# A change to a kernel

A Trainium2 kernel in raw Bass. Each change is traced through the code before it is run; then its result is given, and at the end why.

## The inputs

From the reference program:

~~~python
kernel_name = 'mk_xattn_ffn_d2_seqx_r8_8b9961'
~~~

The reference program's inputs, by name, type and shape:

~~~text
x: float32 [32, 64, 512]
ctx_4096: float32 [32, 64, 512]
mask_1x1xSxS2_ff0: float32 [1, 1, 64, 64]
L0_xattn_Wq_w: float32 [512, 512]
L0_xattn_Wq_b: float32 [512]
L0_xattn_Wk_w: float32 [512, 512]
L0_xattn_Wk_b: float32 [512]
L0_xattn_fn_w: float32 [512]
L0_xattn_qn_w: float32 [512]
L0_xattn_kn_w: float32 [512]
L0_ffn_c1_w: float32 [16, 512]
L0_ffn_c2_w: float32 [1792, 16]
L0_ffn_w1: float32 [1792, 512]
L0_ffn_w2t: float32 [1792, 512]
L1_xattn_Wq: float32 [4096, 512]
L1_xattn_Wk: float32 [1024, 512]
L1_xattn_Wv: float32 [1024, 512]
L1_xattn_Wo: float32 [512, 4096]
L1_xattn_q_norm_w: float32 [128]
L1_xattn_k_norm_w: float32 [128]
L1_ffn_weight: float32 [512, 512]
L1_ffn_bias: float32 [512]
L1_ffn_centroids: float32 [64, 512]
L1_ffn_assignments: int32 [512]
~~~

## The kernel

This version passes the check below. Parts that the changes do not touch are left out, as marked.

~~~python
from contextlib import ExitStack
import numpy as np
import concourse.bass as bass
from concourse import mybir
F32 = mybir.dt.float32
F32R = mybir.dt.float32r
BF16 = mybir.dt.bfloat16
F16 = mybir.dt.float16
I32 = mybir.dt.int32
ALU = mybir.AluOpType
ACT = mybir.ActivationFunctionType
AX = mybir.AxisListType
P = 128
D = 512
KD = D // P
ROWS = 2048
S = 64
CHUNK = 512
TPC = CHUNK // P
NCH = ROWS // CHUNK
NT = ROWS // P
# ... lines 22 to 31 left out
HD = 128
G = H // KVH
NCL = 64
LN_EPS = 1e-5
L0_EPS = 1e-6
L1_EPS = 1e-5
OFF = -3e38
SHARED = KD * G * HD + KD * 2 * HD + G * D + KD * CHUNK
# ... lines 40 to 50 left out
def split_mm(pe, out, a_hi, a_lo, b_hi, b_lo, first, last):
    pe.matmul(out, a_hi, b_hi, start=first, stop=False)
    pe.matmul(out, a_lo, b_hi, start=False, stop=False)
    return pe.matmul(out, a_hi, b_lo, start=False, stop=last)
class Prep:
    def __init__(self, nc, ctx, mem):
        self.m = mem
        sem = lambda n: ctx.enter_context(nc.semaphore(n))
        self.var = sem("ln_var_steps")
        self.rstd, self.shift, self.norm, self.ps = sem("ln_rstd"), sem("ln_shift"), sem("ln_norm"), sem("xT_ps")
        self.hi, self.lo = sem("xT_hi_done"), sem("xT_lo_done")
    def dve_stats(self, dve, p, cn, tiles=range(TPC)):
# ... lines 63 to 75 left out
        dve.tensor_scalar(m.ln_ve[:, :], m.ln_mv[:, :, 1], LN_EPS, ACT_UP ** -2, ALU.add, ALU.mult).then_inc(self.var, 1)
    def pool_rstd(self, pool, p):
        m = self.m
        pool.wait_ge(self.var, 3 * p + 3)
        pool.tensor_tensor(m.ln_rs[:, :], m.ln_ve[:, :], m.neg_half[:, 0:TPC], ALU.pow).then_inc(self.rstd, 1)
        pool.wait_ge(self.rstd, p + 1)
        pool.tensor_tensor(m.ln_sh[:, :], m.ln_nm[:, :], m.ln_rs[:, :], ALU.mult).then_inc(self.shift, 1)
    def dve_norm(self, dve, p, cn):
        m = self.m
        dve.wait_ge(self.rstd, p + 1)
        for t in range(TPC):
            ins = dve.tensor_scalar(m.xln[:, t, :], m.x[:, bass.ts(cn * TPC + t, D)], m.ln_mv[:, t, 0:1],
                                    m.ln_rs[:, t:t + 1], ALU.subtract, ALU.mult)
        ins.then_inc(self.norm, 1)
    def act_norm(self, act, p, cn):
        m = self.m
        act.wait_ge(self.shift, p + 1)
        act.wait_ge(self.ps, p * KD)
        for t in range(TPC):
            ins = act.activation(m.xln[:, t, :], m.x[:, bass.ts(cn * TPC + t, D)], ACT.Identity, bias=m.ln_sh[:, t:t + 1],
                                 scale=m.ln_rs[:, t:t + 1])
        ins.then_inc(self.norm, 1)
    def pe_transpose(self, pe, p, banks, ks=range(KD)):
        m = self.m
        pe.wait_ge(self.norm, p + 1)
        for k in ks:
            for t in range(TPC):
                ins = pe.transpose(banks[k][:, t * P:(t + 1) * P], m.xln[:, t, k * P:(k + 1) * P], m.ident[:, :])
            ins.then_inc(self.ps, 1)
    def act_hi(self, act, p, banks, xT_hi, ks=range(KD)):
        for k in ks:
            act.wait_ge(self.ps, p * KD + k + 1)
            act.copy(xT_hi[:, k, :], banks[k][:, :]).then_inc(self.hi, 1)
    def dve_lo(self, dve, p, banks, xT_hi, xT_lo, ks=range(KD)):
        for k in ks:
            dve.wait_ge(self.hi, p * KD + k + 1)
            dve.tensor_tensor(xT_lo[:, k, :], banks[k][:, :], xT_hi[:, k, :], ALU.subtract).then_inc(self.lo, 1)
    def wait_ready(self, pe, p, k=KD - 1):
        pe.wait_ge(self.lo, p * KD + k + 1)
class Mem:
    pass
def persistent(nc, ctx):
    m = Mem()
    sb = lambda n, s, d=F32: ctx.enter_context(nc.sbuf_tensor(n, s, d))
    m.x = sb("x_res", [P, NT * D])
    m.xT_hi, m.xT_lo = sb("xT_hi", [P, KD, CHUNK], F16), sb("xT_lo", [P, KD, CHUNK], F16)
    m.shared = sb("shared", [P, SHARED])
    m.xln = sb("xln", [P, TPC, D])
    m.ident = sb("ident", [P, P])
    m.ones = sb("ones", [P, 1])
    m.neg_half = sb("neg_half", [P, TPC * G])
    m.ln_st, m.ln_mv = sb("ln_st", [P, TPC, 6]), sb("ln_mv", [P, TPC, 2])
    m.ln_ve, m.ln_rs = sb("ln_ve", [P, TPC]), sb("ln_rs", [P, TPC])
    m.ln_nm, m.ln_sh = sb("ln_nm", [P, TPC]), sb("ln_sh", [P, TPC])
# ... lines 130 to 134 left out
    m.bank = [ctx.enter_context(nc.psum_tensor(f"bank{i}", [P, 512], F32)) for i in range(8)]
    return m
def stage_l0_attention(nc, m, prep, fw, a):
    with ExitStack() as ctx:
        sb = lambda n, s, d=F32: ctx.enter_context(nc.sbuf_tensor("a0_" + n, s, d))
        a0_sems = []
# ... lines 141 to 147 stand in the diff
                 for n in range(2)]
        w_hi = [sb(f"w{n}_hi", [P, KD, D], F32R) for n in "qk"]
        w_lo = [sb(f"w{n}_lo", [P, KD, D], F32R) for n in "qk"]
        w1_raw = [m.shared[:, n * W1P:(n + 1) * W1P] for n in range(2)]
        bq, bk, fnw, wqk = (m.shared[:, 2 * W1P + n * D:2 * W1P + (n + 1) * D] for n in range(4))
        craw = m.shared[:, 2 * W1P + 4 * D:2 * W1P + 6 * D]
        w1_part, w1_pow, w1_scale = sb("w1_part", [P, 4]), sb("w1_pow", [P, 2]), sb("w1_scale", [P, 2])
# ... lines 155 to 183 stand in the diff
        s_wmx, s_wmT, s_w1s = sem("w1_max_steps"), sem("w1_max_ps"), sem("w1_scaled")
        c1_raw = fw.c1_raw[:, :, :].rearrange("p k f -> p (k f)")
# ... lines 186 to 191 stand in the diff
        x_rows, c_rows = a.x.rearrange("(n p) d -> n p d", p=P), a.ctx.rearrange("(n p) d -> n p d", p=P)
        def run(body, tail=None):
            def go(eng):
                body(0, first=True)
                for n in range(1, NT - 2):
                    body(n)
                body(NT - 2, ahead=False)
                body(NT - 1, ahead=False, project=False)
                if tail:
                    tail(NT - 1)
            return go
        @block.sync
        def _(sp):
# ... lines 205 to 219 stand in the diff
            sp.wait_ge(wl_ok, 2 * KD)
            sp.wait_ge(c_zero, 2)
# ... lines 222 to 229 stand in the diff
            pool.memset(m.ident[:, :], 0.0).then_inc(ident_ok, 1)
            pool.memset(m.neg_half[:, :], -0.5).then_inc(half_ok, 1)
            pool.wait_ge(ident_ok, 1)
            pool.affine_select(out=m.ident[:, :], in_=m.ident[:, :], compare_op=ALU.not_equal, fill=1.0, base=0,
                               pattern=[[-1, P]], channel_multiplier=1).then_inc(ident_ok, 1)
            pool.memset(m.ones[:, :], 1.0).then_inc(half_ok, 1)
            pool.memset(fw.c1_raw[:, :, :], 0.0).then_inc(c_zero, 1)
# ... lines 237 to 279 stand in the diff
                pool.wait_ge(cl_ok, 1)
                pool.tensor_tensor(fw.c2st[64:96, :], fw.c2_raw[64:96, :], fw.c2st[64:96, :], ALU.subtract).then_inc(cl_ok, 1)
                pool.wait_ge(cl_ok, 2)
# ... lines 283 to 307 stand in the diff
                act.wait_ge(s_kT, n + 1)
                act.copy(kT_hi[:, :, :], blk(bkT)).then_inc(s_kTh, 1)
            def load_w1(n, p):
# ... lines 311 to 315 left out
            def split_w1(s):
# ... lines 317 to 319 left out
                act.wait_ge(w1_in[p % 2], 16 * (p // 2 + 3))
                act.activation(w1_piece(s), w1_piece(s), ACT.Copy, scale=w1_scale[:, 0:1]).then_inc(s_w1s, 1)
                act.wait_ge(s_w1s, s + 1)
# ... lines 323 to 344 stand in the diff
                    split_w1(SPLIT_AT[n])
                if project and not ahead:
                    act.activation(c1_raw, c1_raw, ACT.Copy, scale=w1_scale[:, 1:2]).then_inc(s_w1s, 1)
# ... lines 348 to 400 stand in the diff
                dve.wait_ge(s_kTh, n + 1)
                dve.tensor_tensor(kT_lo[:, :, :], blk(bkT), kT_hi[:, :, :], ALU.subtract).then_inc(s_kTl, 1)
            def attended(n):
                dve.wait_ge(s_att, n + 1)
                dve.wait_ge(s_rden, n + 1)
                xt = m.x[:, bass.ts(n, D)]
# ... lines 407 to 442 stand in the diff
                    w1_spread()
                if n == 5:
                    w1_scales()
# ... lines 446 to 456 left out
            def w1_scales():
                dve.wait_ge(s_wmT, 1)
                dve.tensor_reduce(w1_top[:, :], b_s[:, 2 * P:4 * P].rearrange("p (w n) -> p w n", w=2), AX.X, ALU.max)\
# ... lines 460 to 468 left out
                dve.tensor_scalar(fw.w1_out[:, :], w1_inv[:, 0:1], 1.0 / ACT_UP, None, ALU.mult).then_inc(s_wmx, 1)
                dve.reciprocal(w1_scale[:, :], w1_inv[:, :]).then_inc(s_wmx, 1)
            dve.memset(off[:, :], OFF).then_inc(off_ok, 1)
# ... lines 472 to 495 stand in the diff
        def _(pe):
            def rows_T(n):
                pe.wait_ge(s_xn, n + 1)
# ... lines 499 to 517 stand in the diff
                    ins = pe.transpose(bqT[:, k * P:(k + 1) * P], qb[:, k * P:(k + 1) * P], m.ident[:, :])
                ins.then_inc(s_qT, 1)
            def k_T(n):
                pe.wait_ge(s_kn, n + 1)
                for k in range(KD):
                    ins = pe.transpose(bkT[:, k * P:(k + 1) * P], kn[:, k * P:(k + 1) * P], m.ident[:, :])
                ins.then_inc(s_kT, 1)
            def attend(n):
                pe.wait_ge(s_pTl, n + 1)
                pe.wait_ge(s_fl, n + 1)
                pe.wait_ge(s_rden, n + 1)
                row = bass.ts(n % RING, D)
# ... lines 530 to 536 stand in the diff
                if n == 6:
                    pe.wait_ge(s_wmx, 8)
                for k in range(KD):
                    ins = split_mm(pe, b_s[:, 0:P], qT_hi[:, k, :], qT_lo[:, k, :], kT_hi[:, k, :], kT_lo[:, k, :],
# ... lines 541 to 543 left out
                    rows_T(n + 2)
                if not first:
# ... lines 546 to 551 stand in the diff
                    for w in range(2):
# ... lines 553 to 566 stand in the diff
            run(body, attend)(pe)
    return a0_sems
# ... lines 569 to 579 left out
def stage_sparse_ffn(nc, m, prep, fw, r, a):
    with ExitStack() as ctx:
        sb = lambda n, s, d=F32: ctx.enter_context(nc.sbuf_tensor("f0_" + n, s, d))
        sem = lambda n: ctx.enter_context(nc.semaphore("f0_" + n))
        bank = m.bank
        i_banks, h_banks, hT_banks, o_banks = bank[0:2], bank[2:4], bank[4:6], bank[6:8]
        low_bank = bank[7]
        prep_banks = [bank[0], bank[1], bank[4], bank[5]]
# ... lines 588 to 602 left out
        raw_in, wh_ok, wl_ok = [sem("raw0_in"), sem("raw1_in")], sem("w2_hi_ok"), sem("w2_ok")
# ... lines 604 to 611 left out
        def _(sp):
            for n in range(NP):
                if n >= 2:
                    sp.wait_ge(wl_ok, n - 1)
# ... lines 616 to 623 left out
        def _(pool):
# ... lines 625 to 633 left out
            def split_w2(n):
                cols = slice(n * PW, (n + 1) * PW)
                pool.wait_ge(wh_ok, n + 1)
                pool.tensor_tensor(w2_lo[:, cols], raw[n % 2], w2_hi[:, cols], ALU.subtract).then_inc(wl_ok, 1)
# ... lines 638 to 653 left out
        def _(act):
            def low_hi(c):
                act.wait_ge(s_low, c + 1)
                act.activation(low[:, :], low_bank[0:RK3, :], ACT.Copy, scale=LOW_DOWN).then_inc(s_lowh, 1)
# ... lines 658 to 662 left out
            def split_w2(n):
                act.wait_ge(raw_in[n % 2], 16 * (n // 2 + 1))
                act.copy(w2_hi[:, n * PW:(n + 1) * PW], raw[n % 2]).then_inc(wh_ok, 1)
# ... lines 666 to 680 left out
        def _(dve):
# ... lines 682 to 703 left out
            def hidden_lo(n, g):
                w = TG[g].stop - TG[g].start
                dve.wait_ge(s_hTh, n * NQ + g + 1)
                dve.tensor_tensor(hT_lo[:, TG[g], :], hT_banks[g % 2][:, 0:w * P].rearrange("p (j s) -> p j s", s=P),
                                  hT_hi[:, TG[g], :], ALU.subtract).then_inc(s_hTl, 1)
            def add_out(n, odd):
                dve.wait_ge(s_o, n + 1)
                xt = m.x[:, bass.ts(n, D)]
                dve.scalar_tensor_tensor(xt, o_banks[odd][:, :], fw.w1_out[:, :], xt, ALU.mult, ALU.add).then_inc(s_x, 1)
            def chunk(c, first=False):
                dve.wait_ge(s_lowh, c + 1)
                dve.scalar_tensor_tensor(low[32:64, :], low_bank[32:64, :], LOW_DOWN, low[32:64, :], ALU.mult,
                                         ALU.subtract).then_inc(s_lowl, 1)
# ... lines 717 to 749 left out
        def _(pe):
# ... lines 751 to 758 left out
            def out_rows(n, g, odd, free=True, split=False):
                pe.wait_ge(s_hTl, n * NQ + g + 1)
                if split:
                    pe.wait_ge(wl_ok, -(-TG[g].stop * D // PW))
# ... lines 763 to 820 left out
def stage_l1_attention_gated_ffn(nc, m, prep, r, a, done_sems):
    p0 = NCH
    with ExitStack() as ctx:
        sb = lambda n, s, d=F32: ctx.enter_context(nc.sbuf_tensor("a1_" + n, s, d))
        sem = lambda n: ctx.enter_context(nc.semaphore("a1_" + n))
        bank = m.bank
        NB = TPC * 2
        q_raw, kv_raw, o_raw = r.q, r.kv, r.o
        craw = [r.c, sb("craw", [P, KD, CHUNK])]
# ... lines 830 to 832 left out
        xT_hi = [m.xT_hi] + [sb(f"xT_hi{c}", [P, KD, CHUNK], F16) for c in range(1, NCH)]
        xT_lo = [m.xT_lo] + [sb(f"xT_lo{c}", [P, KD, CHUNK], F16) for c in range(1, NCH)]
        cT_hi = [sb(f"cT_hi{c}", [P, KD, CHUNK], F16) for c in range(NCH)]
        cT_lo = [sb(f"cT_lo{c}", [P, KD, CHUNK], F16) for c in range(NCH)]
        qT_hi, qT_lo = sb("qT_hi", [P, 2, NB, P], F16), sb("qT_lo", [P, 2, NB, P], F16)
        q2 = sb("q2", [P, 2, NB, P])
        v_hi, v_lo = ([sb(f"v_{w}{e}", [P, TPC, HD], F16) for e in range(2)] for w in ("hi", "lo"))
        kn = sb("kn", [P, TPC, HD])
# ... lines 841 to 846 left out
        kss, kve, krs = sb("kss", [P, TPC]), sb("kve", [P, TPC]), sb("krs", [P, TPC])
        qss, qve, qrs = sb("qss", [P, TPC * G]), sb("qve", [P, TPC * G]), sb("qrs", [P, TPC * G])
# ... lines 849 to 854 left out
        wqk = sb("wqk", [P, 1])
# ... lines 856 to 860 left out
        woh_ok, wol_ok, s_cTh, s_cTl = sem("wo_hi_ok"), sem("wo_ok"), sem("cT_hi_ok"), sem("cT_ok")
        s_kv, s_kvact, s_vl, s_kve, s_krs, s_kn = (sem("kv_ps"), sem("kv_act"), sem("v_ok"), sem("kve_ok"),
                                                   sem("krs_ok"), sem("kn_ok"))
        s_kT, s_kTh, s_kTl = sem("kT_ps"), sem("kT_hi_ok"), sem("kT_ok")
        s_q, s_qact, s_ql, s_qss, s_qve, s_qrs = (sem("q_ps"), sem("q_act"), sem("q_ok"), sem("qss_ps"),
                                                  sem("qve_ok"), sem("qrs_ok"))
# ... lines 867 to 886 left out
        bias, col_sel = craw[0][:, 0, :], craw[0][:, 1, :]
# ... lines 888 to 900 left out
        gw_in, cent_in, const_in, out_in = gsem("w_in"), gsem("cent_in"), gsem("const_in"), gsem("out_written")
# ... lines 902 to 916 left out
        prep_banks = [bank[2], bank[3], bank[0], bank[1]]
# ... lines 918 to 929 left out
        def _(sp):
            sp.dma_start(craw[1][:, :, :], a.ctxT[1]).then_inc(c_in[1], 16)
            sp.dma_start(mask[0:S, :], a.mask).then_inc(mask_in, 16)
            sp.dma_start(mask[S:P, :], a.mask).then_inc(mask_in, 16)
            sp.wait_ge(s_cTl, 1)
            sp.dma_start(craw[0][:, :, :], a.ctxT[2]).then_inc(c_in[0], 16)
# ... lines 936 to 941 left out
            sp.wait_ge(s_cTl, 2)
            sp.dma_start(craw[1][:, :, :], a.ctxT[3]).then_inc(c_in[1], 16)
            sp.wait_ge(s_cTl, 3)
            sp.dma_start(bias, a.l1_b.partition_broadcast(P)).then_inc(const_in, 16)
            sp.wait_ge(s_cTl, 4)
# ... lines 947 to 957 left out
            for n in range(NT):
                sp.wait_ge(s_out, n + 1)
                sp.dma_start(out_tiles[n], m.x[:, bass.ts(n, D)]).then_inc(out_in, 16)
            sp.wait_ge(out_in, 16 * NT)
        @block.gpsimd
        def _(pool):
            def add_mask(i, u):
                pool.wait_ge(s_sc, i * 2 + u + 1)
                pool.tensor_tensor(blocks(prob[u][:, :]), blocks(prob[u][:, :]),
                                   mask[:, :].unsqueeze(1).broadcast_to([P, NB, S]), ALU.add).then_inc(s_mk, 1)
            def normalise(i, u):
                pool.wait_ge(s_rden, i * 2 + u + 1)
                pool.tensor_tensor(blocks(prob[u][:, :]), blocks(prob[u][:, :]),
                                   rden[:, u * NB:(u + 1) * NB].unsqueeze(2).broadcast_to([P, NB, S]),
                                   ALU.mult).then_inc(s_p, 1)
            def roots(n):
                pool.wait_ge(s_kve, n + 1)
                pool.tensor_tensor(krs[:, :], kve[:, :], m.neg_half[:, 0:TPC], ALU.pow).then_inc(s_krs, 1)
                pool.wait_ge(s_qve, n + 1)
                pool.tensor_tensor(qrs[:, :], qve[:, :], m.neg_half[:, :], ALU.pow).then_inc(s_qrs, 1)
# ... lines 978 to 996 left out
            for n in range(NT):
                xt = m.x[:, bass.ts(n, D)]
                pool.wait_ge(s_t, n + 1)
                pool.wait_ge(s_b, n + 1)
                pool.tensor_tensor(xt, xt, gated[n % TPC], ALU.add).then_inc(s_out, 1)
        @block.scalar
        def _(act):
            def split_q(n):
                act.wait_ge(s_ws, n * 5 + 5)
                act.activation(wq_hi[:, :, :], q_raw, ACT.Copy, scale=wscale[:, 0:1]).then_inc(wqh_ok, 1)
# ... lines 1007 to 1012 left out
            def split_o(n):
                act.wait_ge(s_x, n * NCH * TPC + 1)
                act.activation(wo_hi[:, :, :], o_raw, ACT.Copy, scale=wscale[:, 3:4]).then_inc(woh_ok, 1)
            def split_ctx(c):
                act.wait_ge(s_cs, c * 5)
                act.activation(cT_hi[c][:, :, :], craw[c % 2][:, :, :], ACT.Copy, scale=cscale[:, c:c + 1]).then_inc(s_cTh, 1)
# ... lines 1019 to 1022 left out
            def keys_values(n, b, e):
# ... lines 1024 to 1026 left out
                for u in range(2):
                    ins = act.activation(kn[:, 2 * b + u, :], kv[:, u, 0:HD], ACT.Square, scale=KV_DOWN,
                                         accum_out=kss[:, 2 * b + u:2 * b + u + 1])
# ... lines 1030 to 1042 left out
            def gated_exps(c):
# ... lines 1044 to 1046 left out
                for t in range(TPC):
                    col = slice(c * TPC + t, c * TPC + t + 1)
                    ins = act.activation(ex[c % 2][:, t, :], logits_of(c)[:, t, :], ACT.Exp, scale=logit_inv[:, :],
                                         bias=gnm10[:, col], accum_out=gden[:, col])
# ... lines 1051 to 1125 left out
        def _(dve):
# ... lines 1127 to 1200 left out
            def add_out(c, i, t):
                dve.wait_ge(s_o, i * TPC + t + 1)
                xt = m.x[:, bass.ts(c * TPC + t, D)]
# ... lines 1204 to 1223 left out
            def key_squares(c, n):
                dve.tensor_scalar(kve[:, :], kss[:, :], 1.0 / HD, keps[:, c:c + 1], ALU.mult, ALU.add).then_inc(s_kve, 1)
# ... lines 1226 to 1282 left out
            def gated_split():
                dve.wait_ge(gwh_ok, 1)
                dve.scalar_tensor_tensor(gw_lo, gw_raw[:, :, :], gscale[:, 0:1], gw_hi, ALU.mult, ALU.subtract).then_inc(gwl_ok, 1)
                dve.wait_ge(gwh_ok, 2)
                dve.scalar_tensor_tensor(cent_lo, cent_raw, gscale[:, 1:2], cent_hi, ALU.mult, ALU.subtract).then_inc(gwl_ok, 1)
# ... lines 1288 to 1317 left out
            def gated_rows(n):
                _, _, dn = dense_tile(n)
                xt = m.x[:, bass.ts(n, D)]
# ... lines 1321 to 1325 left out
                dve.scalar_tensor_tensor(xt, bias, row_sel[:, n:n + 1], xt, ALU.mult, ALU.add).then_inc(s_b, 1)
            def body(c, g, fresh=False, ahead=True, more=True):
                i = g * NCH + c
                prepare = fresh and c < NCH - 2
                dve.wait_ge(s_qrs, i + 1)
# ... lines 1331 to 1441 left out
            for k in range(KD):
                dve.wait_ge(wqh_ok, k + 1)
                dve.scalar_tensor_tensor(wq_lo[:, k, :], q_raw[:, k, :], wscale[:, 0:1], wq_hi[:, k, :], ALU.mult,
                                         ALU.subtract).then_inc(wql_ok if k == KD - 1 else wq0_ok, 1)
# ... lines 1446 to 1452 left out
            dve.wait_ge(s_cTh, 1)
            dve.scalar_tensor_tensor(cT_lo[0][:, :, :], craw[0][:, :, :], wscale[:, 4:5], cT_hi[0][:, :, :], ALU.mult,
                                     ALU.subtract).then_inc(s_cTl, 1)
# ... lines 1456 to 1479 left out
            dve.tensor_tensor(bias, bias, col_sel, ALU.mult).then_inc(s_colsel, 1)
# ... lines 1481 to 1484 left out
        def _(pe):
# ... lines 1486 to 1490 left out
            def query(c, n, j, weights=None, fresh=None, first=False):
# ... lines 1492 to 1506 left out
                ins.then_inc(s_q, 1)
# ... lines 1508 to 1520 left out
            def query_squares_T(n, t, first=False):
# ... lines 1522 to 1527 left out
                ins.then_inc(s_qss, 1)
            def keys_T(n):
                pe.wait_ge(s_kn, n + 1)
# ... lines 1531 to 1533 left out
            def scores(i, u):
                if u == 0:
                    pe.wait_ge(s_kTl, i + 1)
                    pe.wait_ge(s_ql, (i + 1) * G)
                    pe.wait_ge(s_qve, i + 1)
# ... lines 1539 to 1590 left out
            def body(c, g, fresh=False, ahead=True, more=True):
# ... lines 1592 to 1597 left out
                if fresh:
                    pe.wait_ge(s_cm, (c + 1) * 2)
                    pe.transpose(cmax_bank[:, 0:P], cmax_b[:, :], m.ident[:, :]).then_inc(s_cmT, 1)
# ... lines 1601 to 1629 left out
                if more:
                    if fresh:
                        pe.wait_ge(s_cTl, c + 2)
# ... lines 1633 to 1657 left out
            pe.wait_ge(s_cTl, 1)
# ... lines 1659 to 1681 left out
def network(nc, a):
    with ExitStack() as ctx:
        m = persistent(nc, ctx)
        prep = Prep(nc, ctx, m)
        r = Mem()
        cut = [0, KD * G * HD, KD * (G + 2) * HD, KD * (G + 2) * HD + G * D, SHARED]
        r.q, r.kv, r.o, r.c = (m.shared[:, lo:hi].rearrange("p (k f) -> p k f", k=KD) for lo, hi in zip(cut, cut[1:]))
# ... lines 1689 to 1699 left out
def kernel(**inputs):
    import concourse.bacc as bacc
    from concourse.bass_utils import run_bass_kernel_spmd
    given = {n: np.asarray(v) for n, v in inputs.items()}
    def blocks(w, *lead):
        return w.reshape(*lead, -1, P, w.shape[-1]).swapaxes(-3, -2)
    ctx_rows = given["ctx_4096"].reshape(ROWS, D)
    wk = given["L1_xattn_Wk"].T.reshape(D, KVH, HD)
    wv = given["L1_xattn_Wv"].T.reshape(D, KVH, HD)
    laid = {
        "x": given["x"].reshape(ROWS, D),
# ... lines 1711 to 1716 stand in the diff
        "l0_bk": given["L0_xattn_Wk_b"],
        "l0_fnw": given["L0_xattn_fn_w"],
        "l0_qnw": given["L0_xattn_qn_w"],
        "l0_knw": given["L0_xattn_kn_w"],
        "c1": blocks(given["L0_ffn_c1_w"].T),
        "c2": given["L0_ffn_c2_w"].T,
        "w1": blocks(given["L0_ffn_w1"].T).reshape(P, KD * INTER),
        "w2": blocks(given["L0_ffn_w2t"]).reshape(P, NI * D),
        "l1_wq": blocks(given["L1_xattn_Wq"].T.reshape(D, KVH, G * HD).swapaxes(0, 1), KVH),
        "l1_wkv": blocks(np.concatenate([wk, wv], axis=2).swapaxes(0, 1), KVH),
        "l1_wo": blocks(given["L1_xattn_Wo"].T.reshape(KVH, G * HD, D), KVH),
        "l1_qnw": given["L1_xattn_q_norm_w"].reshape(HD, 1),
        "l1_knw": given["L1_xattn_k_norm_w"].reshape(HD, 1),
        "l1_w": blocks(given["L1_ffn_weight"].T),
        "l1_b": given["L1_ffn_bias"],
        "cent": blocks(given["L1_ffn_centroids"].T),
        "assign": given["L1_ffn_assignments"],
# ... lines 1734 to 1744 left out
~~~

## The check

Each version is built for the chip and then run in the instruction-level simulator with its race detector on. The run must end, and the outputs must be finite and agree with the reference within bounds. A version can fail by a data race, a semaphore race, a deadlock, NaN or inf, wrong values, a read of memory that it has not written, or a refusal by the build. The simulator fills memory that was never written with NaN and refuses most reads of bytes that still belong to an earlier tile. The race detector takes semaphore waits and drains, with what follows from them, as order. Queue order serves between TensorE's matmuls and transposes, except in the row-tile case below; on another engine it does not order a compute instruction's write after an earlier compute instruction's read, whatever the distance. It also counts as data races, when nothing orders them, two engines on one PSUM bank and 32-partition quadrant, reads included; two matmuls from different row tiles of one tiling mode into one bank and quadrant; and two Pool instructions in which different Q7 cores both read or both write the same 16 partitions, the cores being counted from each operand's start partition. A wait on an engine's compute instruction covers its earlier compute instructions. Most reads of SBUF or PSUM bytes last written under another tensor's name are refused, padding included.

## Change 1, to the kernel above

~~~diff
--- before.py
+++ after.py
@@ -141,7 +141,7 @@
         def sem(n):
             a0_sems.append(nc.alloc_semaphore("a0_" + n))
             return a0_sems[-1]
-        bq_bank, bk_bank, bxT, bcT, bqT, bkT, b_s, b_att = m.bank
+        bq_bank, bk_bank, bxT, b_prep, bqT, bkT, b_s, b_att = m.bank
         b_pT = b_s[:, P:2 * P]
         RING = 4
         w_raw = [m.x[:, (NT - 8 + 4 * n) * D:(NT - 4 + 4 * n) * D].rearrange("p (k f) -> p k f", k=KD)
@@ -155,29 +155,34 @@
         w1_max, w1_top, w1_inv = sb("w1_max", [P, 2]), sb("w1_top", [P, 2]), sb("w1_inv", [P, 2])
         off = sb("off", [P, P])
         xT4_hi, xT4_lo = sb("xT_hi", [P, KD, CHUNK], F32R), sb("xT_lo", [P, KD, CHUNK], F32R)
-        xn, cw, f, kn = (m.xln[:, n, :] for n in range(4))
+        xn, cw, kn = (sb(n, [P, D]) for n in ("xn", "cw", "kn"))
+        cT_raw = [sb(f"cT_raw{e}", [P, KD, P]) for e in range(2)]
+        fnw_T = sb("fnw_T", [P, KD])
         f_hi, f_lo = sb("f_hi", [P, RING * D], F32R), sb("f_lo", [P, RING * D], F32R)
         xT_hi, cT_hi, qT_hi, kT_hi = (xT4_hi[:, :, n * P:(n + 1) * P] for n in range(4))
         xT_lo, cT_lo, qT_lo, kT_lo = (xT4_lo[:, :, n * P:(n + 1) * P] for n in range(4))
-        qb, kb, qnw, sq = sb("qb", [P, D]), sb("kb", [P, D]), sb("qnw", [P, D]), sb("sq", [P, D])
+        qb, kb, qnw = sb("qb", [P, D]), sb("kb", [P, D]), kn
+        sq = m.shared[:, SHARED - D:SHARED]
         prob = sb("prob", [P, P])
         pT_hi, pT_lo = sb("pT_hi", [P, P], F32R), sb("pT_lo", [P, P], F32R)
         st, mv, ve, rs = sb("ln_st", [P, 6]), sb("ln_mv", [P, 2]), sb("ln_ve", [P, 1]), sb("ln_rs", [P, 1])
-        css, cve, crs = sb("css", [P, 1]), sb("cve", [P, 1]), sb("crs", [P, 1])
-        qkss, qkve, qkrs = sb("qkss", [P, 2]), sb("qkve", [P, 2]), sb("qkrs", [P, 2])
-        qrs = sb("qrs", [P, 1])
+        nm, sh = sb("ln_nm", [P, 1]), sb("ln_sh", [P, 1])
+        css, cve, crs4 = sb("css", [P, 1]), sb("cve", [P, 1]), sb("crs", [P, RING])
+        crs = lambda n: crs4[:, n % RING:n % RING + 1]
+        kss, kve, krs = sb("kss", [P, 1]), sb("kve", [P, 1]), sb("krs", [P, 1])
+        qss, qve, qrs = sb("qss", [P, 1]), sb("qve", [P, 1]), sb("qrs", [P, 1])
         nmx, den, rden = sb("nmx", [P, 1]), sb("den", [P, 1]), sb("rden", [P, 1])
         const_in, fnw_in, w_in, xc_in, w1_in = sem("const_in"), sem("fnw_in"), [sem("wq_in"), sem("wk_in")], sem("xc_in"), [sem("w1_in0"), sem("w1_in1")]
         ident_ok, off_ok, half_ok = sem("ident_steps"), sem("off_ok"), sem("half_ok")
         c_zero, c_in, ch_ok, cl_ok = sem("c_zero"), sem("c_in"), sem("c_hi_ok"), sem("c_ok")
         wh_ok, wl_ok, wqk_ok, w1h_ok, w1l_ok = sem("w_hi_ok"), sem("w_lo_ok"), sem("wqk_ok"), sem("w1_hi_ok"), sem("w1_ok")
-        s_ve, s_rs, s_xn = sem("ln_var_steps"), sem("ln_rs_ok"), sem("xn_ok")
+        s_ve, s_rs, s_sh, s_xn = sem("ln_var_steps"), sem("ln_rs_ok"), sem("ln_shift_ok"), sem("xn_ok")
         s_css, s_cve, s_crs, s_cw, s_f, s_fl = (sem("css_ok"), sem("cve_ok"), sem("crs_ok"), sem("cw_ok"), sem("f_ok"),
                                                 sem("f_lo_ok"))
-        s_xT, s_cT, s_xTh, s_cTh, s_cTl = sem("xT_ps"), sem("cT_ps"), sem("xT_hi_ok"), sem("cT_hi_ok"), sem("xcT_ok")
-        s_q, s_k, s_qb, s_kb, s_ss, s_qkve, s_qkrs, s_kn = (
-            sem("q_ps"), sem("k_ps"), sem("qb_ok"), sem("kb_ok"), sem("qkss_ok"), sem("qkve_ok"), sem("qkrs_ok"),
-            sem("kn_ok"))
+        s_xT, s_xTh, s_xTl, s_cTh, s_cTl = sem("xT_ps"), sem("xT_hi_ok"), sem("xT_ok"), sem("cT_hi_ok"), sem("cT_ok")
+        s_q, s_k, s_qb, s_kb = sem("q_ps"), sem("k_ps"), sem("qb_ok"), sem("kb_ok")
+        s_kss, s_kve, s_krs, s_kn, s_qss, s_qve, s_qrs = (sem("kss_ok"), sem("kve_ok"), sem("krs_ok"), sem("kn_ok"),
+                                                          sem("qss_ok"), sem("qve_ok"), sem("qrs_ok"))
         s_qT, s_kT, s_qTh, s_kTh, s_kTl = sem("qT_ps"), sem("kT_ps"), sem("qT_hi_ok"), sem("kT_hi_ok"), sem("qkT_ok")
         s_s, s_nmx, s_p, s_rden = sem("s_ps"), sem("scores_max_steps"), sem("prob_ok"), sem("rden_ok")
         s_pT, s_pTh, s_pTl, s_att, s_x = sem("pT_ps"), sem("pT_hi_ok"), sem("pT_ok"), sem("att_ps"), sem("x_ok")
@@ -186,6 +191,9 @@
         block = ctx.enter_context(nc.Block())
         MAX_AT = {n: n - 1 for n in range(1, 5)}
         SPLIT_AT = {n: n - 6 for n in range(6, 14)}
+        PREP_AT = NT - 6
+        PREP_K = {NT - 4 + k: k for k in range(KD)}
+        prep_banks = [b_prep] * KD
         LOAD_AT = {2: 2, 3: 3, 4: 0, 5: 1, 8: 2, 10: 3}
         w1_piece = lambda s: w1_raw[(s // 2) % 2][:, (s % 2) * (W1P // 2):(s % 2 + 1) * (W1P // 2)]
         blk = lambda bank: bank[:, :].rearrange("p (k s) -> p k s", k=KD)
@@ -205,15 +213,16 @@
             def load(n):
                 sp.dma_start(m.x[:, bass.ts(n, D)], x_rows[n]).then_inc(xc_in, 16)
                 sp.dma_start(craw[:, bass.ts(n % 2, D)], c_rows[n]).then_inc(xc_in, 16)
+                sp.dma_start(cT_raw[n % 2][:, :, :], a.l0_ctxT[n]).then_inc(xc_in, 16)
             load(0)
             sp.dma_start(fnw, a.l0_fnw.partition_broadcast(P)).then_inc(fnw_in, 16)
+            sp.dma_start(fnw_T[:, :], a.l0_fnwT).then_inc(fnw_in, 16)
+            sp.dma_start(w_raw[1], a.l0_wk).then_inc(w_in[1], 16)
             sp.dma_start(w_raw[0], a.l0_wq).then_inc(w_in[0], 16)
-            sp.dma_start(w_raw[1], a.l0_wk).then_inc(w_in[1], 16)
             sp.dma_start(bq, a.l0_bq.partition_broadcast(P)).then_inc(const_in, 16)
             sp.dma_start(bk, a.l0_bk.partition_broadcast(P)).then_inc(const_in, 16)
             sp.dma_start(qnw[:, :], a.l0_qnw.partition_broadcast(P)).then_inc(const_in, 16)
             sp.dma_start(wqk, a.l0_knw.partition_broadcast(P)).then_inc(const_in, 16)
-            sp.wait_ge(xc_in, 32)
             load(1)
             for n in range(2):
                 sp.dma_start(w1_raw[n], a.w1[:, n * W1P:(n + 1) * W1P]).then_inc(w1_in[n], 16)
@@ -222,8 +231,10 @@
             for n in range(3):
                 sp.dma_start(fw.c1_raw[:, :, 32 * n:32 * n + RANK], a.c1).then_inc(c_in, 16)
                 sp.dma_start(fw.c2_raw[32 * n:32 * n + RANK, :], a.c2).then_inc(c_in, 16)
-            with sp.Fori(2, NT) as n:
-                sp.wait_ge(s_f, n * 2)
+            for n in range(2, NT):
+                sp.wait_ge(s_f, (n - 1) * 2)
+                sp.wait_ge(s_cw, n - 1)
+                sp.wait_ge(s_cTl, n - 1)
                 load(n)
         @block.gpsimd
         def _(pool):
@@ -237,43 +248,65 @@
             pool.memset(fw.c2_raw[0:RK3, :], 0.0).then_inc(c_zero, 1)
             pool.wait_ge(half_ok, 2)
             pool.wait_ge(c_zero, 2)
-            pool.wait_ge(fnw_in, 16)
-            def normalise(n):
-                pool.wait_ge(xc_in, (n + 1) * 32)
-                pool.tensor_tensor(cw, craw[:, bass.ts(n % 2, D)], fnw, ALU.mult).then_inc(s_cw, 1)
+            pool.wait_ge(fnw_in, 32)
+            def weigh(n):
+                pool.wait_ge(xc_in, (n + 1) * 48)
+                if n:
+                    pool.wait_ge(s_fl, n)
+                pool.tensor_tensor(cw[:, :], craw[:, bass.ts(n % 2, D)], fnw, ALU.mult).then_inc(s_cw, 1)
+            def roots(n):
                 pool.wait_ge(s_ve, n * 3 + 3)
                 pool.tensor_tensor(rs[:, :], ve[:, :], m.neg_half[:, 0:1], ALU.pow).then_inc(s_rs, 1)
+                pool.wait_ge(s_rs, n + 1)
+                pool.tensor_tensor(sh[:, :], nm[:, :], rs[:, :], ALU.mult).then_inc(s_sh, 1)
                 pool.wait_ge(s_cve, n + 1)
-                pool.tensor_tensor(crs[:, :], cve[:, :], m.neg_half[:, 0:1], ALU.pow).then_inc(s_crs, 1)
+                pool.tensor_tensor(crs(n), cve[:, :], m.neg_half[:, 0:1], ALU.pow).then_inc(s_crs, 1)
             def features_lo(n):
                 pool.wait_ge(s_f, n * 2 + 2)
-                pool.tensor_tensor(f_lo[:, bass.ts(n % RING, D)], f, f_hi[:, bass.ts(n % RING, D)],
+                pool.tensor_tensor(f_lo[:, bass.ts(n % RING, D)], cw[:, :], f_hi[:, bass.ts(n % RING, D)],
                                    ALU.subtract).then_inc(s_fl, 1)
-            def project_qk(n):
-                pool.wait_ge(s_qkve, n + 1)
-                pool.tensor_tensor(qkrs[:, :], qkve[:, :], m.neg_half[:, 0:2], ALU.pow).then_inc(s_qkrs, 1)
+            def features_T(n):
+                pool.wait_ge(s_cTh, n + 1)
+                pool.tensor_tensor(cT_lo[:, :, :], cT_raw[n % 2][:, :, :], cT_hi[:, :, :], ALU.subtract).then_inc(s_cTl, 1)
+            def key_root(n):
+                pool.wait_ge(s_kve, n + 1)
+                pool.tensor_tensor(krs[:, :], kve[:, :], m.neg_half[:, 0:1], ALU.pow).then_inc(s_krs, 1)
+            def query_root(n):
+                pool.wait_ge(s_qve, n + 1)
+                pool.tensor_tensor(qrs[:, :], qve[:, :], m.neg_half[:, 0:1], ALU.pow).then_inc(s_qrs, 1)
             def body(n, first=False, ahead=True, project=True):
                 if ahead:
-                    normalise(n + 2)
+                    roots(n + 2)
+                if project:
+                    key_root(n + 1)
+                if ahead:
+                    features_lo(n + 2)
+                    features_T(n + 2)
+                if n == PREP_AT:
+                    prep.pool_rstd(pool, 0)
                 if n - 1 in SPLIT_AT:
                     split_w1(SPLIT_AT[n - 1])
                 if project:
-                    project_qk(n + 1)
-                if ahead:
-                    features_lo(n + 2)
-                elif project:
-                    prep.pool_rstd(pool, 0)
-                else:
+                    query_root(n + 1)
+                if n < NT - 3:
+                    weigh(n + 3)
+                if not project:
                     split_c1_c2()
             def split_w1(s):
                 cols = bass.ts(s, W1P // 2)
                 pool.wait_ge(w1h_ok, s + 1)
                 pool.tensor_tensor(fw.w1_lo[:, cols], w1_piece(s), fw.w1_hi[:, cols], ALU.subtract).then_inc(w1l_ok, 1)
-            normalise(0)
+            weigh(0)
+            roots(0)
+            features_T(0)
             features_lo(0)
-            normalise(1)
+            weigh(1)
+            roots(1)
             features_lo(1)
-            project_qk(0)
+            features_T(1)
+            key_root(0)
+            query_root(0)
+            weigh(2)
             def split_c1_c2():
                 pool.wait_ge(ch_ok, 2)
                 pool.tensor_tensor(fw.c1_lo[:, :, :], fw.c1_raw[:, :, :], fw.c1_hi[:, :, :], ALU.subtract).then_inc(cl_ok, 1)
@@ -283,25 +316,33 @@
             run(body)(pool)
         @block.scalar
         def _(act):
+            def squares_c(n):
+                act.wait_ge(xc_in, (n + 1) * 48)
+                act.activation(sq, craw[:, bass.ts(n % 2, D)], ACT.Square, accum_out=css[:, :]).then_inc(s_css, 1)
             def normalise(n):
-                act.wait_ge(xc_in, (n + 1) * 32)
-                act.activation(sq[:, :], craw[:, bass.ts(n % 2, D)], ACT.Square, accum_out=css[:, :]).then_inc(s_css, 1)
+                act.wait_ge(s_sh, n + 1)
+                act.activation(xn[:, :], m.x[:, bass.ts(n, D)], ACT.Identity, bias=sh[:, :], scale=rs[:, :]).then_inc(s_xn, 1)
+            def features(n):
                 act.wait_ge(s_cw, n + 1)
                 act.wait_ge(s_crs, n + 1)
-                act.activation(f, cw, ACT.Copy, scale=crs[:, :]).then_inc(s_f, 1)
-            def features_hi(n):
-                act.activation(f_hi[:, bass.ts(n % RING, D)], cw, ACT.Copy, scale=crs[:, :]).then_inc(s_f, 1)
+                if n >= RING:
+                    act.wait_ge(s_att, n - RING + 1)
+                act.activation(f_hi[:, bass.ts(n % RING, D)], cw[:, :], ACT.Copy, scale=crs(n)).then_inc(s_f, 1)
+                act.activation(cw[:, :], cw[:, :], ACT.Copy, scale=crs(n)).then_inc(s_f, 1)
             def rows_T(n):
                 act.wait_ge(s_xT, n + 1)
                 act.copy(xT_hi[:, :, :], blk(bxT)).then_inc(s_xTh, 1)
             def features_T(n):
-                act.wait_ge(s_cT, n + 1)
-                act.copy(cT_hi[:, :, :], blk(bcT)).then_inc(s_cTh, 1)
-            def squares(n):
+                act.wait_ge(xc_in, (n + 1) * 48)
+                if n:
+                    act.wait_ge(s_k, n)
+                act.copy(cT_hi[:, :, :], cT_raw[n % 2][:, :, :]).then_inc(s_cTh, 1)
+            def key_squares(n):
+                act.wait_ge(s_kb, n + 1)
+                act.activation(sq, kb[:, :], ACT.Square, accum_out=kss[:, :]).then_inc(s_kss, 1)
+            def query_squares(n):
                 act.wait_ge(s_qb, n + 1)
-                act.activation(qnw[:, :], qb[:, :], ACT.Square, accum_out=qkss[:, 0:1])
-                act.wait_ge(s_kb, n + 1)
-                act.activation(sq[:, :], kb[:, :], ACT.Square, accum_out=qkss[:, 1:2]).then_inc(s_ss, 1)
+                act.activation(sq, qb[:, :], ACT.Square, accum_out=qss[:, :]).then_inc(s_qss, 1)
             def qk_T(n):
                 act.wait_ge(s_qT, n + 1)
                 act.copy(qT_hi[:, :, :], blk(bqT)).then_inc(s_qTh, 1)
@@ -323,22 +364,27 @@
                 act.copy(fw.w1_hi[:, bass.ts(s, W1P // 2)], w1_piece(s)).then_inc(w1h_ok, 1)
             def body(n, first=False, ahead=True, project=True):
                 if ahead:
+                    squares_c(n + 2)
                     normalise(n + 2)
                 if project:
-                    squares(n + 1)
+                    key_squares(n + 1)
                 if ahead:
-                    features_hi(n + 2)
+                    features(n + 2)
+                    features_T(n + 2)
+                if n == PREP_AT + 1:
+                    prep.act_norm(act, 0, 0)
+                if project:
+                    query_squares(n + 1)
+                if ahead:
                     rows_T(n + 2)
                 act.wait_ge(s_nmx, n * 2 + 2)
                 act.activation(prob[:, :], prob[:, :], ACT.Exp, bias=nmx[:, :], accum_out=den[:, :]).then_inc(s_p, 1)
-                if ahead:
-                    features_T(n + 2)
                 if project:
                     qk_T(n + 1)
                 act.wait_ge(s_pT, n + 1)
                 act.copy(pT_hi[:, :], b_pT).then_inc(s_pTh, 1)
-                if not project:
-                    prep.act_hi(act, 0, m.bank[2:6], m.xT_hi)
+                if n in PREP_K:
+                    prep.act_hi(act, 0, prep_banks, m.xT_hi, [PREP_K[n]])
                 if n in LOAD_AT:
                     load_w1(n, LOAD_AT[n])
                 if n in SPLIT_AT:
@@ -348,53 +394,60 @@
                     act.wait_ge(s_w1s, 9)
                     act.copy(fw.c1_hi[:, :, :], fw.c1_raw[:, :, :]).then_inc(ch_ok, 1)
                     act.copy(fw.c2st[:, :], fw.c2_raw[0:RK3, :]).then_inc(ch_ok, 1)
+            squares_c(0)
+            features_T(0)
             normalise(0)
-            features_hi(0)
+            act.wait_ge(w_in[1], 16)
+            act.wait_ge(fnw_in, 32)
+            for k in range(KD):
+                act.activation(w_hi[1][:, k, :], w_raw[1][:, k, :], ACT.Copy, scale=fnw_T[:, k:k + 1]).then_inc(wh_ok, 1)
             rows_T(0)
-            features_T(0)
-            for n in range(2):
-                act.wait_ge(w_in[n], 16)
-                for k in range(KD):
-                    act.copy(w_hi[n][:, k, :], w_raw[n][:, k, :]).then_inc(wh_ok, 1)
+            act.wait_ge(w_in[0], 16)
+            for k in range(KD):
+                act.copy(w_hi[0][:, k, :], w_raw[0][:, k, :]).then_inc(wh_ok, 1)
+            features(0)
+            squares_c(1)
             normalise(1)
-            features_hi(1)
-            squares(0)
+            key_squares(0)
+            features(1)
+            features_T(1)
+            query_squares(0)
             rows_T(1)
-            features_T(1)
             qk_T(0)
             run(body)(act)
         @block.vector
         def _(dve):
-            def normalise(n):
+            def statistics(n):
                 xt = m.x[:, bass.ts(n, D)]
-                dve.wait_ge(xc_in, (n + 1) * 32)
+                dve.wait_ge(xc_in, (n + 1) * 48)
                 dve.bn_stats(st[:, :], xt).then_inc(s_ve, 1)
                 dve.wait_ge(s_ve, n * 3 + 1)
                 dve.memset(ve[:, :], LN_EPS)
                 dve.bn_aggr(mv[:, :], st[:, :]).then_inc(s_ve, 1)
                 dve.wait_ge(s_ve, n * 3 + 2)
+                dve.tensor_scalar(nm[:, :], mv[:, 0:1], -1.0, None, ALU.mult)
                 dve.tensor_scalar(ve[:, :], mv[:, 1:2], LN_EPS, None, ALU.add).then_inc(s_ve, 1)
                 dve.wait_ge(s_css, n + 1)
                 dve.tensor_scalar(cve[:, :], css[:, :], 1.0 / D, L0_EPS, ALU.mult, ALU.add).then_inc(s_cve, 1)
-                dve.wait_ge(s_rs, n + 1)
-                dve.tensor_scalar(xn, xt, mv[:, 0:1], rs[:, :], ALU.subtract, ALU.mult).then_inc(s_xn, 1)
             def rows_T(n):
                 dve.wait_ge(s_xTh, n + 1)
-                dve.tensor_tensor(xT_lo[:, :, :], blk(bxT), xT_hi[:, :, :], ALU.subtract).then_inc(s_cTl, 1)
-            def features_T(n):
-                dve.wait_ge(s_cTh, n + 1)
-                dve.tensor_tensor(cT_lo[:, :, :], blk(bcT), cT_hi[:, :, :], ALU.subtract).then_inc(s_cTl, 1)
-            def biases(n):
+                dve.tensor_tensor(xT_lo[:, :, :], blk(bxT), xT_hi[:, :, :], ALU.subtract).then_inc(s_xTl, 1)
+            def key_bias(n):
+                dve.wait_ge(s_k, n + 1)
+                dve.wait_ge(s_crs, n + 1)
+                dve.scalar_tensor_tensor(kb[:, :], bk_bank[:, :], crs(n), bk, ALU.mult, ALU.add).then_inc(s_kb, 1)
+            def key_mean(n):
+                dve.wait_ge(s_kss, n + 1)
+                dve.tensor_scalar(kve[:, :], kss[:, :], D * L0_EPS, None, ALU.add).then_inc(s_kve, 1)
+            def query_bias(n):
                 dve.wait_ge(s_q, n + 1)
                 dve.tensor_tensor(qb[:, :], bq_bank[:, :], bq, ALU.add).then_inc(s_qb, 1)
-                dve.wait_ge(s_k, n + 1)
-                dve.tensor_tensor(kb[:, :], bk_bank[:, :], bk, ALU.add).then_inc(s_kb, 1)
-            def mean_squares(n):
-                dve.wait_ge(s_ss, n + 1)
-                dve.tensor_scalar(qkve[:, :], qkss[:, :], D * L0_EPS, None, ALU.add).then_inc(s_qkve, 1)
+            def query_mean(n):
+                dve.wait_ge(s_qss, n + 1)
+                dve.tensor_scalar(qve[:, :], qss[:, :], D * L0_EPS, None, ALU.add).then_inc(s_qve, 1)
             def scale_keys(n):
-                dve.wait_ge(s_qkrs, n + 1)
-                dve.scalar_tensor_tensor(kn, kb[:, :], qkrs[:, 1:2], wqk, ALU.mult, ALU.mult).then_inc(s_kn, 1)
+                dve.wait_ge(s_krs, n + 1)
+                dve.scalar_tensor_tensor(kn[:, :], kb[:, :], krs[:, :], wqk, ALU.mult, ALU.mult).then_inc(s_kn, 1)
             def qk_T(n):
                 dve.wait_ge(s_qTh, n + 1)
                 dve.tensor_tensor(qT_lo[:, :, :], blk(bqT), qT_hi[:, :, :], ALU.subtract)
@@ -407,36 +460,34 @@
                 dve.scalar_tensor_tensor(xt, b_att[:, :], rden[:, :], xt, ALU.mult, ALU.add).then_inc(s_x, 1)
             def body(n, first=False, ahead=True, project=True):
                 if ahead:
-                    normalise(n + 2)
+                    statistics(n + 2)
                 if project:
-                    biases(n + 1)
+                    key_bias(n + 1)
+                    key_mean(n + 1)
+                    scale_keys(n + 1)
+                    query_bias(n + 1)
                 dve.wait_ge(s_s, n + 1)
+                dve.wait_ge(s_qrs, n + 1)
                 dve.scalar_tensor_tensor(prob[:, :], b_s[:, 0:P], qrs[:, :], off[:, :], ALU.mult, ALU.add).then_inc(s_nmx, 1)
-                if project:
-                    mean_squares(n + 1)
                 dve.wait_ge(s_nmx, n * 2 + 1)
                 dve.tensor_reduce(nmx[:, :], prob[:, :], AX.X, ALU.max, negate=True).then_inc(s_nmx, 1)
                 if project:
-                    scale_keys(n + 1)
-                else:
-                    prep.dve_norm(dve, 0, 0)
+                    query_mean(n + 1)
                 if ahead:
                     rows_T(n + 2)
-                    features_T(n + 2)
                 if not first:
                     attended(n - 1)
                     dve.wait_ge(s_x, n)
                 dve.wait_ge(s_p, n + 1)
                 dve.reciprocal(rden[:, :], den[:, :]).then_inc(s_rden, 1)
                 if project:
-                    dve.tensor_copy(qrs[:, :], qkrs[:, 0:1])
                     qk_T(n + 1)
                 dve.wait_ge(s_pTh, n + 1)
                 dve.tensor_tensor(pT_lo[:, :], b_pT, pT_hi[:, :], ALU.subtract).then_inc(s_pTl, 1)
-                if not project:
-                    prep.dve_lo(dve, 0, m.bank[2:6], m.xT_hi, m.xT_lo)
-                elif not ahead:
+                if n == PREP_AT:
                     prep.dve_stats(dve, 0, 0)
+                if n in PREP_K:
+                    prep.dve_lo(dve, 0, prep_banks, m.xT_hi, m.xT_lo, [PREP_K[n]])
                 if n in MAX_AT:
                     w1_largest(MAX_AT[n])
                 if n == 4:
@@ -472,24 +523,27 @@
             dve.wait_ge(off_ok, 1)
             dve.memset(off[0:S, 0:S], 0.0)
             dve.memset(off[S:P, S:P], 0.0).then_inc(off_ok, 1)
-            normalise(0)
+            statistics(0)
+            dve.wait_ge(w_in[1], 16)
+            for k in range(KD):
+                dve.wait_ge(wh_ok, k + 1)
+                dve.scalar_tensor_tensor(w_lo[1][:, k, :], w_raw[1][:, k, :], fnw_T[:, k:k + 1], w_hi[1][:, k, :],
+                                         ALU.mult, ALU.subtract).then_inc(wl_ok, 1)
             rows_T(0)
-            features_T(0)
-            for n in range(2):
-                for k in range(KD):
-                    dve.wait_ge(wh_ok, n * KD + k + 1)
-                    dve.tensor_tensor(w_lo[n][:, k, :], w_raw[n][:, k, :], w_hi[n][:, k, :], ALU.subtract).then_inc(wl_ok, 1)
-            normalise(1)
+            for k in range(KD):
+                dve.wait_ge(wh_ok, KD + k + 1)
+                dve.tensor_tensor(w_lo[0][:, k, :], w_raw[0][:, k, :], w_hi[0][:, k, :], ALU.subtract).then_inc(wl_ok, 1)
+            statistics(1)
             dve.wait_ge(const_in, 64)
             dve.scalar_tensor_tensor(wqk, qnw[:, :], float(D) ** 0.5, wqk, ALU.mult, ALU.mult).then_inc(wqk_ok, 1)
             dve.wait_ge(wqk_ok, 1)
             dve.wait_ge(off_ok, 2)
-            biases(0)
-            mean_squares(0)
+            key_bias(0)
+            key_mean(0)
+            scale_keys(0)
+            query_bias(0)
+            query_mean(0)
             rows_T(1)
-            scale_keys(0)
-            features_T(1)
-            dve.tensor_copy(qrs[:, :], qkrs[:, 0:1])
             qk_T(0)
             run(body, attended)(dve)
         @block.tensor
@@ -499,19 +553,22 @@
                 for k in range(KD):
                     ins = pe.transpose(bxT[:, k * P:(k + 1) * P], xn[:, k * P:(k + 1) * P], m.ident[:, :])
                 ins.then_inc(s_xT, 1)
-                pe.wait_ge(s_f, n * 2 + 1)
+            def project_k(n, first=False):
+                pe.wait_ge(s_cTl, n + 1)
                 for k in range(KD):
-                    ins = pe.transpose(bcT[:, k * P:(k + 1) * P], f[:, k * P:(k + 1) * P], m.ident[:, :])
-                ins.then_inc(s_cT, 1)
-            def project_qk(n, first=False):
-                for bank, hi, lo, w, s in ((bq_bank, xT_hi, xT_lo, 0, s_q), (bk_bank, cT_hi, cT_lo, 1, s_k)):
-                    pe.wait_ge(s_cTl, n * 2 + w + 1)
-                    for k in range(KD):
-                        if first:
-                            pe.wait_ge(wl_ok, w * KD + k + 1)
-                        ins = split_mm(pe, bank[:, :], hi[:, k, :], lo[:, k, :], w_hi[w][:, k, :], w_lo[w][:, k, :],
-                                       k == 0, k == KD - 1)
-                    ins.then_inc(s, 1)
+                    if first:
+                        pe.wait_ge(wl_ok, k + 1)
+                    ins = split_mm(pe, bk_bank[:, :], cT_hi[:, k, :], cT_lo[:, k, :], w_hi[1][:, k, :], w_lo[1][:, k, :],
+                                   k == 0, k == KD - 1)
+                ins.then_inc(s_k, 1)
+            def project_q(n, first=False):
+                pe.wait_ge(s_xTl, n + 1)
+                for k in range(KD):
+                    if first:
+                        pe.wait_ge(wl_ok, KD + k + 1)
+                    ins = split_mm(pe, bq_bank[:, :], xT_hi[:, k, :], xT_lo[:, k, :], w_hi[0][:, k, :], w_lo[0][:, k, :],
+                                   k == 0, k == KD - 1)
+                ins.then_inc(s_q, 1)
             def q_T(n):
                 pe.wait_ge(s_qb, n + 1)
                 for k in range(KD):
@@ -530,7 +587,8 @@
                 split_mm(pe, b_att[:, :], pT_hi[:, :], pT_lo[:, :], f_hi[:, row], f_lo[:, row], True, True).then_inc(s_att, 1)
             def body(n, first=False, ahead=True, project=True):
                 if project:
-                    project_qk(n + 1)
+                    project_k(n + 1)
+                    project_q(n + 1)
                 pe.wait_ge(s_kTl, n + 1)
                 if not first:
                     pe.wait_ge(s_pTl, n)
@@ -546,6 +604,11 @@
                     attend(n - 1)
                 if project:
                     q_T(n + 1)
+                    k_T(n + 1)
+                if n in PREP_K:
+                    if PREP_K[n]:
+                        pe.wait_ge(prep.lo, PREP_K[n])
+                    prep.pe_transpose(pe, 0, prep_banks, [PREP_K[n]])
                 pe.wait_ge(s_p, n + 1)
                 if n == 5:
                     pe.wait_ge(s_wmx, 7)
@@ -553,14 +616,11 @@
                         ins = pe.transpose(b_s[:, (2 + w) * P:(3 + w) * P], m.wmax_b[:, w, :], m.ident[:, :])
                     ins.then_inc(s_wmT, 1)
                 pe.transpose(b_pT, prob[:, :], m.ident[:, :]).then_inc(s_pT, 1)
-                if project:
-                    k_T(n + 1)
-                else:
-                    prep.pe_transpose(pe, 0, m.bank[2:6])
             pe.wait_ge(ident_ok, 2)
             pe.wait_ge(half_ok, 2)
             rows_T(0)
-            project_qk(0, first=True)
+            project_k(0, first=True)
+            project_q(0, first=True)
             rows_T(1)
             q_T(0)
             k_T(0)
@@ -1711,6 +1771,8 @@
         "ctx": ctx_rows,
         "ctxT": ctx_rows.reshape(NCH, CHUNK, KD, P).transpose(0, 3, 2, 1),
         "mask": given["mask_1x1xSxS2_ff0"].reshape(S, S),
+        "l0_ctxT": ctx_rows.reshape(NT, P, KD, P).transpose(0, 3, 2, 1),
+        "l0_fnwT": given["L0_xattn_fn_w"].reshape(KD, P).T,
         "l0_wq": blocks(given["L0_xattn_Wq_w"].T),
         "l0_wk": blocks(given["L0_xattn_Wk_w"].T),
         "l0_bq": given["L0_xattn_Wq_b"],
~~~

### Trace

1. The hunks in order:
- Banks: `bcT` (bank 3) becomes `b_prep`.
- Buffers: own `xn`, `cw`, `kn`; new `cT_raw[2]`, `fnw_T`, `nm`, `sh`, `crs4` and split k/q statistics. `qnw` becomes `kn`. `sq` becomes the tail of `m.shared`.
- Semaphores: `s_xTl`, `s_sh`, `s_kss`, `s_kve`, `s_krs`, `s_qss`, `s_qve`, `s_qrs` added. `s_cT`, `s_ss`, `s_qkve`, `s_qkrs` dropped.
- Tables: `PREP_AT` = 10, `PREP_K` = {12:0, 13:1, 14:2, 15:3}.
- SP: a third DMA per `load`, Wk before Wq, `sp.wait_ge(xc_in, 32)` removed, loop gates changed.
- Pool: `weigh`, `roots`, `features_T`, separate roots.
- ACT: normalises x, splits `cT_raw`, scales Wk by `fnw_T`.
- DVE: `key_bias` scales by `crs(n)`; statistics split.
- PE: `project_k` and `project_q` separate; prep transposes spread over four bodies.
- Host: `l0_ctxT`, `l0_fnwT`.

2. Bank 3. The old transposes and reads of `bcT` are all gone, so its only users are the prep steps. For k=1, PE runs `pe.wait_ge(prep.lo, PREP_K[n])`, that is lo ≥ 1. DVE reaches that after reading the bank for k=0, and it had waited on `hi`, so ACT's read is done too. The shared bank closes.

3. Aliased `qnw`. The DMA fills `kn` under that name, and DVE reads it after `const_in` 64. `dve.wait_ge(wqk_ok, 1)` then precedes `scale_keys(0)`, which writes `kn`. The write after read is ordered by a wait.

4. `sq`. G follows from `qss [P, TPC*G]` against `qT_hi [P, 2, NB, P]`: 2*8 = 16 tiles, so G=4. SHARED = 2048+1024+2048+2048 = 7168, and `sq` is columns 6656 to 7168. `craw` ends at 2*W1P + 3072. They are disjoint if W1P ≤ 1792. W1P stands in left-out lines, so this stays open and carries no verdict.

5. Small statistics. Could `statistics(1)` overwrite `nm` before Pool reads it? DVE first runs `rows_T(0)`, waiting `s_xTh`, which follows `s_xT`, `s_xn` and ACT's wait on `s_sh` 1. Ordered. `cve` is written after `s_css` n+1. ACT issues `squares_c(1)` after `features(0)`, which waited `s_crs` 1, so Pool's read of `cve` is done. `sh` for tile 1 is written after DVE's `statistics(1)`, which stands behind `s_xn` 1.

6. `cw` and the ring. `weigh(1)` waits `s_fl` 1. That increment follows `s_f` 2, so both ACT accesses of tile 0 are done. `features(4)` waits `s_att` 1, so slot 0 of `f_hi` has been read. `f_lo` slot 0 is written after `s_f` 10, behind the same wait. `cT_hi` for tile 1 waits `s_k` 1, and `cT_lo` follows `s_cTh`. These close.

7. Projection. `xT_hi` is rewritten by ACT `rows_T(n+2)` after `query_squares(n+1)`, hence after `s_qb` and `s_q` n+2. `bk_bank` is rewritten after PE's `k_T(n)`, which waited `s_kn` and so the earlier `key_bias(n)`. DVE reads `qrs` for tile n before `query_mean(n+1)`, and Pool rewrites it only after that mean's `s_qve`. The first-use weight waits match the new order: Wk increments `wl_ok` to 4, Wq to 8.

8. Cycles. At body 10, Pool waits inside `pool_rstd` for statistics made at the end of DVE body 10. DVE needs `s_qrs` 11 there, already given at body 9, and `s_krs` 12, given earlier in Pool body 10. `query_mean(11)` needs ACT's `s_qss` 12, and ACT depends on no later Pool step for it: `cw` for tile 12 came from `weigh(12)` in body 9. So DVE reaches `dve_stats`. In the loads, `weigh(n+3)` needs `load(n+3)`, gated by `s_f` 2(n+2), `s_cw` n+2 and `s_cTl` n+2. All belong to tile n+1 and are met before. No cycle appears.

9. Now the loads. `load(0)` issues three DMAs, each +16 on `xc_in`. Then come the constant and weight DMAs on other semaphores, then `load(1)` with three more +16 on `xc_in`. The removed line `sp.wait_ge(xc_in, 32)` was the only SP wait between them, and the hunk shows the whole region. Consumers of tile 0 wait `xc_in` ≥ 48: Pool `weigh(0)`, ACT `squares_c(0)` and `features_T(0)`, DVE `statistics(0)`.

10. Question: can 48 be reached other than by tile 0's three DMAs? Six DMAs may be in flight, worth 96. The Trainium skill's DMA page says completion is not FIFO per issuing engine. It also says that two in-flight DMAs sharing one semaphore let a wait pass early on the later one's increments. Two of tile 0 and one of tile 1 give 48 with, for example, `cT_raw[0]` unwritten. SP issue order does not settle it. The suspicion holds.

11. Do the loop gates put order back for later tiles? At n=2 SP waits `s_f` 2, `s_cw` 1, `s_cTl` 1, all products of tile 0. None says that `load(1)` has landed. `load(2)` is issued, and tile 1's consumers wait 96 while up to 144 can arrive. Before the change the gate was `s_f` ≥ 4, which needed tile 1's features and hence `xc_in` 64. At a middle trip, n=8, `s_f` ≥ 14 proves tile 6 only, so `load(7)` and `load(8)` may be in flight together. At n=15, tiles 14 and 15 overlap alike. The fault repeats on every trip.

12. Is the reuse of slots also at fault? `load(2)` overwrites `craw` half 0 and `cT_raw[0]`. `s_cw` 1 covers Pool's read, `s_f` 2 covers `squares_c(0)`, and `s_cTl` 1 covers both `cT_raw` reads. Given valid consumer waits, the reuse is sound. The weight image in `m.x` tiles 8 to 15 is guarded by `sp.wait_ge(wl_ok, 2 * KD)` before the loop. Only the completion count is ambiguous.

13. Of the other DMA semaphores, `fnw_in` receives 32 and is waited at 32, `const_in` 64 at 64, and `w_in` is one each. Those waits need every increment and are sound.

14. Weighing. The fault met first is at tile 0: a wait for 48 on `xc_in` that increments of `load(0)` or `load(1)` can meet. It exists on every schedule, because no wait separates the two groups. The unordered reads of `craw`, `cT_raw` and `m.x` against their DMAs follow from the same wait, so a data race report is the second possibility. The size of W1P is an unsettled extra risk. The expected first failure is a semaphore race on `xc_in`.

Verdict before the run: it fails with a semaphore race (chance of passing: 6 in 100).

### Result

The version failed with a semaphore race.

~~~text
SemaphoreRace: SP (I-63) increments semaphore 118:a0_xc_in from 48 to 64 and is not ordered after DVE (I-964)'s wait for it >= 48, which can be met by SP (I-52) (incremented it to 16), SP (I-53) (incremented it to 32), SP (I-54) (incremented it to 48) and also by SP (I-53) (incremented it to 32), SP (I-54) (incremented it to 48) and this update: on hardware the wait may pass after either.
~~~

## Why change 1 failed

Another version passed the same check. Against the failing version:

~~~diff
--- before.py
+++ after.py
@@ -223,6 +223,7 @@
             sp.dma_start(bk, a.l0_bk.partition_broadcast(P)).then_inc(const_in, 16)
             sp.dma_start(qnw[:, :], a.l0_qnw.partition_broadcast(P)).then_inc(const_in, 16)
             sp.dma_start(wqk, a.l0_knw.partition_broadcast(P)).then_inc(const_in, 16)
+            sp.wait_ge(xc_in, 48)
             load(1)
             for n in range(2):
                 sp.dma_start(w1_raw[n], a.w1[:, n * W1P:(n + 1) * W1P]).then_inc(w1_in[n], 16)
@@ -233,7 +234,8 @@
                 sp.dma_start(fw.c2_raw[32 * n:32 * n + RANK, :], a.c2).then_inc(c_in, 16)
             for n in range(2, NT):
                 sp.wait_ge(s_f, (n - 1) * 2)
-                sp.wait_ge(s_cw, n - 1)
+                sp.wait_ge(s_cw, n)
+                sp.wait_ge(s_ve, (n - 1) * 3 + 1)
                 sp.wait_ge(s_cTl, n - 1)
                 load(n)
         @block.gpsimd
@@ -318,6 +320,10 @@
         def _(act):
             def squares_c(n):
                 act.wait_ge(xc_in, (n + 1) * 48)
+                if n == 1:
+                    act.wait_ge(s_css, 1)
+                elif n >= 2:
+                    act.wait_ge(s_qss, n - 1)
                 act.activation(sq, craw[:, bass.ts(n % 2, D)], ACT.Square, accum_out=css[:, :]).then_inc(s_css, 1)
             def normalise(n):
                 act.wait_ge(s_sh, n + 1)
@@ -339,9 +345,13 @@
                 act.copy(cT_hi[:, :, :], cT_raw[n % 2][:, :, :]).then_inc(s_cTh, 1)
             def key_squares(n):
                 act.wait_ge(s_kb, n + 1)
+                act.wait_ge(s_css, min(n + 2, NT))
+                if n:
+                    act.wait_ge(s_qss, n)
                 act.activation(sq, kb[:, :], ACT.Square, accum_out=kss[:, :]).then_inc(s_kss, 1)
             def query_squares(n):
                 act.wait_ge(s_qb, n + 1)
+                act.wait_ge(s_kss, n + 1)
                 act.activation(sq, qb[:, :], ACT.Square, accum_out=qss[:, :]).then_inc(s_qss, 1)
             def qk_T(n):
                 act.wait_ge(s_qT, n + 1)
~~~

`load(0)` puts three +16 increments on `xc_in`, and `load(1)` puts three more there. The change removed `sp.wait_ge(xc_in, 32)` between them without adding a wait for 48. I-52, I-53 and I-54 are tile 0's DMAs; eight constant and weight DMAs follow, so I-63 is `load(1)`'s first.

DVE's wait for 48, evidently in `statistics(0)`, can be met by 52+53+54 or by 53+54+63. In the second case I-52, the `m.x` tile that `bn_stats` reads, may be missing. The rule comes from the message and from the Trainium skill's DMA page: in-flight DMAs sharing a semaphore can fill each other's count, and completion is not FIFO.

`sp.wait_ge(xc_in, 48)` cures the first pair. In the loop, the failing gate `s_f` ≥ (n-1)*2 proves only tile n-2. `sp.wait_ge(s_cw, n)` requires `weigh(n-1)`, which waited for `xc_in` ≥ n*48, so tile n-1 has landed before `load(n)`. `sp.wait_ge(s_ve, (n - 1) * 3 + 1)` also orders the load after DVE's own wait; its separate need is not run. The passing version also adds ACT waits on `s_css`, `s_kss` and `s_qss` before the writes of `sq`. They do not touch the count on `xc_in`, and their separate need is not run either.

The passing kernel before the change had the 32 wait and the gate `s_f` ≥ n*2. A chip could read stale or missing rows, so this is a cure.

The trace in hindsight. The forecast was right. Step 10 decided it, with step 9 supplying the removed wait; the message confirms the pair at 48. Step 11's loop fault was not reached by the run, but the code supports it, and the passing version removes it through `s_cw` ≥ n. Step 4 left the bound W1P ≤ 1792 open because the value is in left-out lines. The failing result does not settle it, since the run stopped at `xc_in`; the passing version leaves `sq` in the same columns and passes. The trace looked at where `sq` lies but not at the order of ACT's repeated writes to it, before which the passing version adds waits. The named data race follows from the same early wait and is absent once that wait is unambiguous.

To carry over. When a change adds a DMA to a group on a shared semaphore or moves the gates of later groups, and a wait names only the count up to an earlier group, check before each new group that the issuer has proof that the previous group's full count arrived. A gate on work from two tiles back does not give it.
